# A change to a kernel

A Trainium2 kernel in raw Bass. Each change is traced through the code before it is run; then its result is given, and at the end why.

## The inputs

From the reference program:

~~~python
kernel_name = 'mk_vit_tower_d1_tok_img1024_r4_75a554'
~~~

The reference program's inputs, by name, type and shape:

~~~text
x: float32 [64, 3, 224, 224]
L0_tok_W: float32 [256, 768]
L0_tok_b: float32 [256]
L0_attn_qk: float32 [256, 256]
L0_attn_ov: float32 [256, 256]
L0_ffn_W_r: float32 [256, 256]
L0_ffn_W_k: float32 [256, 256]
L0_ffn_W_v: float32 [256, 256]
L0_ffn_mu_r: float32 [256]
L0_ffn_mu_k: float32 [256]
~~~

## The kernel

This version passes the check below.

~~~python
from contextlib import ExitStack
import concourse.bass as bass
from concourse import mybir
import numpy as np
F32 = mybir.dt.float32
F32R = mybir.dt.float32r
ALU = mybir.AluOpType
ACT = mybir.ActivationFunctionType
AX = mybir.AxisListType
N, CH, IMG, PS, D = 64, 3, 224, 16, 256
G = IMG // PS
T = G * G
TT = T // 2
PAIR = 2 * T
DC = D // 128
PIXELS = CH * PS * PS
PC = PIXELS // 128
PG = PC // 2
STEPS = N // 2
SCALE = 1.0 / 16.0
EPS = 1e-5
MASKED = -(2.0 ** 126)
UNROLL = 2
PEELED = 5
LOOPED = (STEPS - 2 - PEELED) // UNROLL * UNROLL
LAST = 3
class At:
    def __init__(self, off, base=None):
        self.off, self.base = off, base
    def __add__(self, k):
        return At(self.off + k, self.base)
    def times(self, k, c=0):
        return k * self.off + c if self.base is None else self.base * k + (k * self.off + c)
def due(count):
    return not isinstance(count, int) or count > 0
def live(s):
    if s.base is not None:
        return True, True, True, True, True
    k = s.off
    return k + 1 < STEPS, k < STEPS, 1 <= k <= STEPS, 2 <= k <= STEPS + 1, 3 <= k <= STEPS + 2
def block_kernel(nc, x, Wp, b, qk, ov, Wr, Wk, Wv, mu_r, mu_k, pos, out):
    with ExitStack() as ctx:
        def sb(name, shape, dt=F32):
            return ctx.enter_context(nc.sbuf_tensor(name, shape, dt))
        def ps(name):
            return ctx.enter_context(nc.psum_tensor(name, [128, 2, 512], F32))
        def sem(name):
            return ctx.enter_context(nc.semaphore(name))
        ident = sb("ident", [128, 128])
        mask_f = sb("mask_f", [TT, TT])
        ident_r = sb("ident_r", [TT, TT], F32R)
        mask_r = sb("mask_r", [TT, TT], F32R)
        minus_half = sb("minus_half", [TT, 4])
        bias = sb("bias", [128, DC])
        pos_s = sb("pos_s", [128, DC])
        mur = sb("mur", [128, DC])
        muk = sb("muk", [128, DC])
        raw_p = sb("raw_p", [128, PC, D])
        WpH, WpL = sb("WpH", [128, PC, D], F32R), sb("WpL", [128, PC, D], F32R)
        raw = [sb(f"raw_{n}", [128, DC, D]) for n in ("qk", "ov", "Wr", "Wk", "Wv")]
        qkH, qkL = sb("qkH", [128, DC, D], F32R), sb("qkL", [128, DC, D], F32R)
        ovH, ovL = sb("ovH", [128, DC, D], F32R), sb("ovL", [128, DC, D], F32R)
        WrH, WrL = sb("WrH", [128, DC, D], F32R), sb("WrL", [128, DC, D], F32R)
        WkH, WkL = sb("WkH", [128, DC, D], F32R), sb("WkL", [128, DC, D], F32R)
        WvH, WvL = sb("WvH", [128, DC, D], F32R), sb("WvL", [128, DC, D], F32R)
        mix_weights = list(zip(raw, (qkH, ovH, WrH, WkH, WvH), (qkL, ovL, WrL, WkL, WvL)))
        pix = [sb(f"pix{k}", [128, PC, PAIR]) for k in range(2)]
        patH, patL = sb("patH", [128, PC, PAIR], F32R), sb("patL", [128, PC, PAIR], F32R)
        hT = sb("hT", [128, DC, PAIR])
        h = [sb(f"h{k}", [TT, 4, D]) for k in range(2)]
        xn = [sb(f"xn{k}", [TT, 4, D]) for k in range(2)]
        xnTH, xnTL = sb("xnTH", [128, DC, PAIR], F32R), sb("xnTL", [128, DC, PAIR], F32R)
        qH, qL = sb("qH", [128, DC, PAIR], F32R), sb("qL", [128, DC, PAIR], F32R)
        P = sb("P", [TT, 2, 3 * TT])
        PT = sb("PT", [TT, 2, 3 * TT])
        aH, aL = sb("aH", [128, DC, PAIR], F32R), sb("aL", [128, DC, PAIR], F32R)
        h2 = [sb(f"h2_{k}", [TT, 4, D]) for k in range(2)]
        xn2 = sb("xn2", [TT, 4, D])
        x2T = sb("x2T", [128, DC, 2, T + 1])
        dif = sb("dif", [128, DC, PAIR])
        xr, xk = sb("xr", [128, DC, PAIR]), sb("xk", [128, DC, PAIR])
        xrH, xrL = sb("xrH", [128, DC, PAIR], F32R), sb("xrL", [128, DC, PAIR], F32R)
        xkH, xkL = sb("xkH", [128, DC, PAIR], F32R), sb("xkL", [128, DC, PAIR], F32R)
        kk = sb("kk", [128, DC, PAIR])
        kkH, kkL = sb("kkH", [128, DC, PAIR], F32R), sb("kkL", [128, DC, PAIR], F32R)
        gate = sb("gate", [128, DC, PAIR])
        res = [sb(f"res{k}", [TT, 4, D]) for k in range(2)]
        stat = {v: sb(f"stat{v}", [TT, 4, 6]) for v in "XY"}
        mean_gap = {v: sb(f"mean_gap{v}", [TT, 4]) for v in "XY"}
        neg_mean2 = {v: sb(f"neg_mean2{v}", [TT, 4]) for v in "XY"}
        m2_eps = {v: sb(f"m2_eps{v}", [TT, 4]) for v in "XY"}
        var_eps = {v: sb(f"var_eps{v}", [TT, 4]) for v in "XY"}
        neg_mean = {v: sb(f"neg_mean{v}", [TT, 4]) for v in "XY"}
        rstd = {v: sb(f"rstd{v}", [TT, 4]) for v in "XY"}
        shift = {v: sb(f"shift{v}", [TT, 4]) for v in "XY"}
        neg_max = sb("neg_max", [TT, 2, 2])
        exp_bias = sb("exp_bias", [TT, 2, 2])
        row_sum = sb("row_sum", [TT, 2, 2])
        row_inv = sb("row_inv", [TT, 2, 2])
        psX, psW, psY, psZ = ps("psX"), ps("psW"), ps("psY"), ps("psZ")
        s_wp = [sem(f"wp_loaded{g}") for g in range(PG)]
        s_first = [sem(f"first_pair_loaded{g}") for g in range(PG)]
        s_w = [sem(f"weight_loaded{n}") for n in range(5)]
        s_cols = sem("columns_loaded")
        s_z0 = sem("memsets")
        s_const = sem("pool_constants")
        s_round = sem("ident_and_mask_rounded")
        s_zero = sem("x2T_zeroed")
        s_bias = sem("bias_summed")
        s_wph, s_wpl = sem("wp_high"), sem("wp_low")
        s_wh, s_wl = sem("weights_high"), sem("weights_low")
        s_pix = [sem(f"pix_loaded{k}") for k in range(2)]
        s_zh, s_zl = sem("patches_high"), sem("patches_low")
        s_zl_pool = sem("patches_low_by_pool")
        s_zp, s_ze = sem("embed_pe"), sem("embedded")
        s_x1, s_x2, s_x3, s_x4, s_x5, s_x6, s_x7 = (sem(f"x{k}_pe") for k in range(1, 8))
        s_h = sem("h_in_token_layout")
        s_bn = {v: sem(f"bn{v}") for v in "XY"}
        s_parts = {v: sem(f"variance_parts{v}") for v in "XY"}
        s_var = {v: sem(f"var{v}") for v in "XY"}
        s_rstd = {v: sem(f"rstd_done{v}") for v in "XY"}
        s_shift = {v: sem(f"shift_done{v}") for v in "XY"}
        s_norm = {v: sem(f"normed{v}_by_scalar") for v in "XY"}
        s_norm_dve = {v: sem(f"normed{v}_by_vector") for v in "XY"}
        s_x2h, s_x2l = sem("xnT_high"), sem("xnT_low")
        s_x3h, s_x3l = sem("q_high"), sem("q_low")
        s_max, s_ebias, s_exp, s_inv, s_prob = (
            sem("neg_max_done"), sem("exp_bias_done"), sem("exp_done"), sem("inverse_done"), sem("probs"))
        s_pt = sem("probsT")
        s_x6h, s_x6l = sem("attended_high"), sem("attended_low")
        s_h2 = sem("h2_done")
        s_y2, s_y3r, s_y3k, s_y4, s_y5 = (sem(f"y{k}_pe") for k in ("2", "3r", "3k", "4", "5"))
        s_x2T, s_dif = sem("x2T_done"), sem("dif_done")
        s_xr, s_xk = sem("xr_done"), sem("xk_done")
        s_xrh, s_xkh, s_xrl, s_xkl = sem("xr_high"), sem("xk_high"), sem("xr_low"), sem("xk_low")
        s_tanh, s_relu, s_kk, s_kkh, s_kkl = (
            sem("tanh_done"), sem("relu_done"), sem("square_done"), sem("square_high"), sem("square_low"))
        s_gated, s_sum = sem("gated"), sem("result")
        s_out = [sem(f"stored{k}") for k in range(2)]
        block = ctx.enter_context(nc.Block())
        def schedule(eng, prologue, step):
            prologue()
            for s in range(PEELED):
                step(At(s), s)
            with eng.Fori(0, LOOPED, UNROLL) as base:
                for j in range(UNROLL):
                    step(At(PEELED + j, base), PEELED + j)
            for s in range(PEELED + LOOPED, STEPS + LAST):
                step(At(s), s)
        @block.sync
        def _(sp):
            def prologue():
                for g in range(PG):
                    sp.dma_start(pix[0][:, 2 * g:2 * g + 2, :], x[0, :, 2 * g:2 * g + 2, :]).then_inc(s_first[g], 16)
                sp.dma_start(pix[1][:], x[1]).then_inc(s_pix[1], 16)
            def step(s, k):
                Z, X, U, V, W = live(s)
                w = s + -3
                if s.base is not None or s.off + 2 < STEPS:
                    pair = (s + 2).times(1)
                    if s.base is not None:
                        pair = nc.s_assert_within(pair, 0, STEPS - 1, skip_runtime_bounds_check_because=
                                                  "the loop's last step is STEPS - 3")
                    sp.wait_ge(s_zp, s.times(DC, DC))
                    src = x[bass.ds(pair, 1)].rearrange("n p c t -> p (n c) t")
                    sp.dma_start(pix[k % 2][:], src).then_inc(s_pix[k % 2], 16)
                if W:
                    sp.wait_ge(s_sum, w.times(2, 2))
                    dst = out[bass.ds(w.times(1), 1)].rearrange("w t p d -> p (w t) d")
                    sp.dma_start(dst, res[(k - 3) % 2][:]).then_inc(s_out[(k - 3) % 2], 16)
            schedule(sp, prologue, step)
            for k in range(2):
                sp.wait_ge(s_out[k], 16 * (STEPS // 2))
        @block.gpsimd
        def _(pool):
            def prologue():
                pool.memset(ident[:], 0.0).then_inc(s_z0, 1)
                pool.memset(mask_f[:], 0.0).then_inc(s_z0, 1)
                pool.memset(minus_half[:], -0.5).then_inc(s_const, 1)
                pool.wait_ge(s_z0, 2)
                pool.affine_select(out=ident[:], in_=ident[:], compare_op=ALU.not_equal, fill=1.0,
                                   base=0, pattern=[[-1, 128]], channel_multiplier=1).then_inc(s_const, 1)
                pool.affine_select(out=mask_f[:], in_=mask_f[:], compare_op=ALU.is_ge, fill=MASKED,
                                   base=0, pattern=[[-1, TT]], channel_multiplier=1).then_inc(s_const, 1)
                pool.wait_ge(s_const, 3)
            def rstd_of(v, a):
                pool.wait_ge(s_var[v], a.times(1, 1))
                pool.tensor_tensor(rstd[v][:], var_eps[v][:], minus_half[:], ALU.pow).then_inc(s_rstd[v], 1)
                pool.wait_ge(s_rstd[v], a.times(1, 1))
                pool.wait_ge(s_parts[v], a.times(5, 5))
                pool.tensor_tensor(shift[v][:], neg_mean[v][:], rstd[v][:], ALU.mult).then_inc(s_shift[v], 1)
            def low(c, full, high, o):
                return pool.tensor_tensor(o[:, c, :], full[:, c, :], high[:, c, :].bitcast(F32), ALU.subtract)
            def step(s, k):
                Z, X, U, V, W = live(s)
                u, v, w, z = s + -1, s + -2, s + -3, s + 1
                if X:
                    rstd_of("X", s)
                if Z:
                    pool.wait_ge(s_zh, z.times(PG, 2))
                    pool.tensor_tensor(patL[:, 2:4, :], pix[(k + 1) % 2][:, 2:4, :],
                                       patH[:, 2:4, :].bitcast(F32), ALU.subtract).then_inc(s_zl_pool, 1)
                if U:
                    rstd_of("Y", u)
                if V and X:
                    for c in range(DC):
                        pool.wait_ge(s_kkh, v.times(DC, c + 1))
                        low(c, kk, kkH, kkL).then_inc(s_kkl, 1)
                if U and X:
                    for c in range(DC):
                        pool.wait_ge(s_xrh, u.times(DC, c + 1))
                        low(c, xr, xrH, xrL).then_inc(s_xrl, 1)
                if U:
                    for c in range(DC):
                        pool.wait_ge(s_xkh, u.times(DC, c + 1))
                        low(c, xk, xkH, xkL).then_inc(s_xkl, 1)
            schedule(pool, prologue, step)
        @block.scalar
        def _(act):
            def copy(o, i):
                return act.activation(o, i, ACT.Copy)
            def patches_high(k, g):
                return copy(patH[:, 2 * g:2 * g + 2, :], pix[k % 2][:, 2 * g:2 * g + 2, :])
            def tokens(z, m):
                read = z.times(2)
                if due(read):
                    act.wait_ge(s_x1, read)
                act.wait_ge(s_zp, z.times(DC, m + 1))
                act.activation(hT[:, m, :], psZ[:, m, 0:PAIR], ACT.Identity, bias=bias[:, m:m + 1]).then_inc(s_ze, 1)
            def normed(v, a, src, dst):
                act.wait_ge(s_shift[v], a.times(1, 1))
                for t in (0, 1):
                    act.activation(dst[:, t, :], src[:, t, :], ACT.Identity,
                                   bias=shift[v][:, t:t + 1], scale=rstd[v][:, t:t + 1]).then_inc(s_norm[v], 1)
            def highs(a, s_src, src, dst, s_done):
                for c in range(DC):
                    act.wait_ge(s_src, a.times(DC, c + 1))
                    copy(dst[:, c, :], src[:, c, 0:PAIR]).then_inc(s_done, 1)
            def weight_high(n):
                act.wait_ge(s_w[n], 16)
                copy(mix_weights[n][1][:], mix_weights[n][0][:]).then_inc(s_wh, 1)
            def prologue():
                for g in range(PG):
                    act.dma_start(raw_p[:, 2 * g:2 * g + 2, :], Wp[:, 2 * g:2 * g + 2, :]).then_inc(s_wp[g], 16)
                for dst, src in ((pos_s, pos), (bias, b), (mur, mu_r), (muk, mu_k)):
                    act.dma_start(dst[:], src).then_inc(s_cols, 16)
                for n, w in enumerate((qk, ov, Wr, Wk, Wv)):
                    act.dma_start(raw[n][:], w).then_inc(s_w[n], 16)
                for g in range(PG):
                    act.wait_ge(s_wp[g], 16)
                    copy(WpH[:, 2 * g:2 * g + 2, :], raw_p[:, 2 * g:2 * g + 2, :]).then_inc(s_wph, 1)
                    act.wait_ge(s_first[g], 16)
                    patches_high(0, g).then_inc(s_zh, 1)
                weight_high(0)
                act.wait_ge(s_bias, 1)
                for m in range(DC):
                    tokens(At(0), m)
            def step(s, k):
                Z, X, U, V, W = live(s)
                u, v, w, z = s + -1, s + -2, s + -3, s + 1
                def patch_group(g):
                    if Z:
                        if g == 0:
                            act.wait_ge(s_pix[(k + 1) % 2], z.times(8, 8 * ((k + 1) % 2)))
                            act.wait_ge(s_zp, z.times(DC))
                        patches_high(k + 1, g).then_inc(s_zh, 1)
                if U:
                    for i in range(2):
                        act.wait_ge(s_x5, u.times(2, i + 1))
                        copy(PT[:, i, :], psW[0:TT, i, 0:3 * TT]).then_inc(s_pt, 1)
                if X:
                    read = s.times(2, -2)
                    if due(read):
                        act.wait_ge(s_h2, read)
                    for j in range(2):
                        act.wait_ge(s_x1, s.times(2, j + 1))
                        copy(h[k % 2][:, 2 * j:2 * j + 2, :],
                             psX[0:TT, j, :].rearrange("p (t d) -> p t d", t=2)).then_inc(s_h, 1)
                if U:
                    highs(u, s_x6, psW, aH, s_x6h)
                patch_group(0)
                patch_group(1)
                if V:
                    for c in range(DC):
                        act.wait_ge(s_y3r, v.times(DC, c + 1))
                        act.activation(gate[:, c, :], psY[:, c, 0:PAIR], ACT.Tanh, scale=0.5).then_inc(s_tanh, 1)
                patch_group(2)
                if X:
                    normed("X", s, h[k % 2], xn[k % 2])
                if V:
                    for c in range(DC):
                        act.wait_ge(s_y3k, v.times(DC, c + 1))
                        act.activation(kk[:, c, :], psY[:, c, 0:PAIR], ACT.Relu).then_inc(s_relu, 1)
                if X:
                    highs(s, s_x2, psX, xnTH, s_x2h)
                if V:
                    highs(v, s_kk, kk, kkH, s_kkh)
                if U:
                    normed("Y", u, h2[(k - 1) % 2], xn2)
                if Z:
                    tokens(z, 0)
                if X:
                    highs(s, s_x3, psX, qH, s_x3h)
                if k == 0:
                    for n in range(1, 5):
                        weight_high(n)
                if U:
                    mixed = u.times(DC)
                    if due(mixed):
                        act.wait_ge(s_xk, mixed)
                    else:
                        act.wait_ge(s_zero, 1)
                    for c in range(DC):
                        act.wait_ge(s_y2, u.times(DC, c + 1))
                        copy(x2T[:, c, :, 1:T + 1],
                             psY[:, c, 0:PAIR].rearrange("p (i t) -> p i t", i=2)).then_inc(s_x2T, 1)
                    highs(u, s_xr, xr, xrH, s_xrh)
                    highs(u, s_xk, xk, xkH, s_xkh)
                if X:
                    act.wait_ge(s_ebias, s.times(1, 1))
                    for i in range(2):
                        for q in range(2):
                            lo, hi = (0, TT) if q == 0 else (TT, 3 * TT)
                            act.activation(P[:, i, lo:hi], psX[0:TT, i, lo:hi], ACT.Exp,
                                           bias=exp_bias[:, q, i:i + 1], scale=SCALE,
                                           accum_out=row_sum[:, q, i:i + 1]).then_inc(s_exp, 1)
                if Z:
                    tokens(z, 1)
            schedule(act, prologue, step)
        @block.vector
        def _(dve):
            def low(o, full, high):
                return dve.tensor_tensor(o, full, high.bitcast(F32), ALU.subtract)
            def patches_low(k, g):
                two = slice(2 * g, 2 * g + 2)
                return low(patL[:, two, :], pix[k % 2][:, two, :], patH[:, two, :])
            def statistics(v, a, src):
                for t in range(4):
                    if v == "X":
                        dve.wait_ge(s_h, a.times(2, t // 2 + 1))
                    else:
                        dve.wait_ge(s_h2, a.times(2, t // 2 + 1))
                    dve.bn_stats(stat[v][:, t, :], src[:, t, :]).then_inc(s_bn[v], 1)
                mean_e, m2_e, mean_o, m2_o = (stat[v][:, :, j] for j in (1, 2, 4, 5))
                dve.wait_ge(s_bn[v], a.times(4, 4))
                dve.tensor_tensor(mean_gap[v][:], mean_e, mean_o, ALU.subtract).then_inc(s_parts[v], 1)
                dve.scalar_tensor_tensor(neg_mean2[v][:], mean_e, -1.0, mean_o, ALU.mult, ALU.subtract
                                         ).then_inc(s_parts[v], 1)
                dve.scalar_tensor_tensor(m2_eps[v][:], m2_e, D * EPS, m2_o, ALU.add, ALU.add
                                         ).then_inc(s_parts[v], 1)
                dve.wait_ge(s_parts[v], a.times(5, 1))
                dve.scalar_tensor_tensor(mean_gap[v][:], mean_gap[v][:], 0.25, mean_gap[v][:], ALU.mult, ALU.mult
                                         ).then_inc(s_parts[v], 1)
                dve.wait_ge(s_parts[v], a.times(5, 2))
                dve.tensor_scalar_mul(neg_mean[v][:], neg_mean2[v][:], 0.5).then_inc(s_parts[v], 1)
                dve.wait_ge(s_parts[v], a.times(5, 4))
                dve.scalar_tensor_tensor(var_eps[v][:], m2_eps[v][:], 1.0 / D, mean_gap[v][:], ALU.mult, ALU.add
                                         ).then_inc(s_var[v], 1)
            def normed(v, a, src, dst):
                dve.wait_ge(s_shift[v], a.times(1, 1))
                for t in (2, 3):
                    dve.tensor_scalar(dst[:, t, :], src[:, t, :], rstd[v][:, t:t + 1], shift[v][:, t:t + 1],
                                      ALU.mult, ALU.add).then_inc(s_norm_dve[v], 1)
            def lows(a, s_high, src, high, dst, s_done):
                for c in range(DC):
                    dve.wait_ge(s_high, a.times(DC, c + 1))
                    low(dst[:, c, :], src[:, c, 0:PAIR], high[:, c, :]).then_inc(s_done, 1)
            def weight_low(n):
                dve.wait_ge(s_wh, n + 1)
                full, high, lo = mix_weights[n]
                low(lo[:], full[:], high[:]).then_inc(s_wl, 1)
            def prologue():
                dve.memset(x2T[:, :, :, 0:1], 0.0).then_inc(s_zero, 1)
                for g in range(PG):
                    two = slice(2 * g, 2 * g + 2)
                    dve.wait_ge(s_wph, g + 1)
                    low(WpL[:, two, :], raw_p[:, two, :], WpH[:, two, :]).then_inc(s_wpl, 1)
                    dve.wait_ge(s_zh, g + 1)
                    patches_low(0, g).then_inc(s_zl, 1)
                dve.wait_ge(s_cols, 16 * 4)
                dve.tensor_tensor(bias[:], bias[:], pos_s[:], ALU.add).then_inc(s_bias, 1)
                weight_low(0)
                dve.wait_ge(s_const, 3)
                dve.tensor_copy(ident_r[:], ident[0:TT, 0:TT]).then_inc(s_round, 1)
                dve.tensor_copy(mask_r[:], mask_f[:]).then_inc(s_round, 1)
            def step(s, k):
                Z, X, U, V, W = live(s)
                u, v, w, z = s + -1, s + -2, s + -3, s + 1
                def gated():
                    for c in range(DC):
                        dve.wait_ge(s_y4, v.times(DC, c + 1))
                        dve.scalar_tensor_tensor(gate[:, c, :], gate[:, c, :], 1.0, psY[:, c, 0:PAIR],
                                                 ALU.add, ALU.mult).then_inc(s_gated, 1)
                def patch_group(g):
                    if Z:
                        dve.wait_ge(s_zh, z.times(PG, g + 1))
                        patches_low(k + 1, g).then_inc(s_zl, 1)
                if W:
                    stored = w.times(8, -8 * ((k - 3) % 2))
                    if due(stored):
                        dve.wait_ge(s_out[(k - 3) % 2], stored)
                    for j in range(2):
                        two = slice(2 * j, 2 * j + 2)
                        dve.wait_ge(s_y5, w.times(2, j + 1))
                        dve.scalar_tensor_tensor(res[(k - 3) % 2][:, two, :],
                                                 psY[0:TT, j, :].rearrange("p (t d) -> p t d", t=2), 0.5,
                                                 h2[(k - 3) % 2][:, two, :], ALU.mult, ALU.add).then_inc(s_sum, 1)
                if X:
                    statistics("X", s, h[k % 2])
                if U:
                    lows(u, s_x6h, psW, aH, aL, s_x6l)
                patch_group(0)
                patch_group(2)
                if X:
                    normed("X", s, h[k % 2], xn[k % 2])
                if U:
                    read = u.times(2, -2)
                    if due(read):
                        dve.wait_ge(s_sum, read)
                    for j in range(2):
                        dve.wait_ge(s_x7, u.times(2, j + 1))
                        two = slice(2 * j, 2 * j + 2)
                        dve.tensor_tensor(h2[(k - 1) % 2][:, two, :],
                                          psW[0:TT, j, :].rearrange("p (t d) -> p t d", t=2),
                                          h[(k - 1) % 2][:, two, :], ALU.add).then_inc(s_h2, 1)
                    statistics("Y", u, h2[(k - 1) % 2])
                if V:
                    for c in range(DC):
                        dve.wait_ge(s_relu, v.times(DC, c + 1))
                        dve.tensor_tensor(kk[:, c, :], psY[:, c, 0:PAIR], kk[:, c, :], ALU.mult).then_inc(s_kk, 1)
                if V and not X:
                    for c in range(DC):
                        dve.wait_ge(s_kkh, v.times(DC, c + 1))
                        low(kkL[:, c, :], kk[:, c, :], kkH[:, c, :]).then_inc(s_kkl, 1)
                if X:
                    lows(s, s_x2h, psX, xnTH, xnTL, s_x2l)
                if U:
                    normed("Y", u, h2[(k - 1) % 2], xn2)
                if X:
                    lows(s, s_x3h, psX, qH, qL, s_x3l)
                if k == 0:
                    for n in range(1, 5):
                        weight_low(n)
                def mixed(c, mu, o):
                    return dve.scalar_tensor_tensor(o[:, c, :].rearrange("p (i t) -> p i t", i=2),
                                                    dif[:, c, :].rearrange("p (i t) -> p i t", i=2),
                                                    mu[:, c:c + 1], x2T[:, c, :, 0:T], ALU.mult, ALU.add)
                if U:
                    if due(u.times(DC)):
                        dve.wait_ge(s_xk, u.times(DC))
                    for c in range(DC):
                        dve.wait_ge(s_x2T, u.times(DC, c + 1))
                        dve.tensor_tensor(dif[:, c, :].rearrange("p (i t) -> p i t", i=2),
                                          x2T[:, c, :, 1:T + 1], x2T[:, c, :, 0:T], ALU.subtract).then_inc(s_dif, 1)
                    for c in range(DC):
                        dve.wait_ge(s_dif, u.times(DC, c + 1))
                        if due(u.times(DC)):
                            dve.wait_ge(s_xrl, u.times(DC))
                        mixed(c, mur, xr).then_inc(s_xr, 1)
                    for c in range(DC):
                        if due(u.times(DC)):
                            dve.wait_ge(s_xkl, u.times(DC))
                        mixed(c, muk, xk).then_inc(s_xk, 1)
                if U and not X:
                    for c in range(DC):
                        dve.wait_ge(s_xrh, u.times(DC, c + 1))
                        low(xrL[:, c, :], xr[:, c, :], xrH[:, c, :]).then_inc(s_xrl, 1)
                if X:
                    dve.wait_ge(s_x4, s.times(2, 2))
                    for q in range(2):
                        lo, hi = (0, TT) if q == 0 else (TT, 3 * TT)
                        dve.tensor_reduce(neg_max[:, q, :], psX[0:TT, :, lo:hi], axis=AX.X, op=ALU.max,
                                          negate=True).then_inc(s_max, 1)
                    dve.wait_ge(s_max, s.times(2, 2))
                    dve.tensor_scalar_mul(exp_bias[:], neg_max[:], SCALE).then_inc(s_ebias, 1)
                if X:
                    dve.wait_ge(s_exp, s.times(4, 4))
                    dve.reciprocal(row_inv[:], row_sum[:]).then_inc(s_inv, 1)
                    dve.wait_ge(s_inv, s.times(1, 1))
                    for i in range(2):
                        for q in range(2):
                            lo, hi = (0, TT) if q == 0 else (TT, 3 * TT)
                            dve.tensor_scalar_mul(P[:, i, lo:hi], P[:, i, lo:hi],
                                                  row_inv[:, q, i:i + 1]).then_inc(s_prob, 1)
                if V:
                    gated()
            schedule(dve, prologue, step)
        @block.tensor
        def _(pe):
            def three_pass(o, left, right, first=True, last=True):
                (lh, ll), (rh, rl) = left, right
                pe.matmul(o, lh, rh, start=first, stop=False)
                pe.matmul(o, lh, rl, start=False, stop=False)
                return pe.matmul(o, ll, rh, start=False, stop=last)
            def to_d(a, o, weights, data, s_ready, s_done):
                (wh, wl), (dh, dl) = weights, data
                for m in range(DC):
                    e = slice(m * 128, (m + 1) * 128)
                    for c in range(DC):
                        if m == 0:
                            pe.wait_ge(s_ready, a.times(DC, c + 1))
                        mm = three_pass(o[:, m, 0:PAIR], (wh[:, c, e], wl[:, c, e]), (dh[:, c, :], dl[:, c, :]),
                                        c == 0, c == DC - 1)
                    mm.then_inc(s_done, 1)
            def to_tokens(a, o, weights, data, s_ready, s_done):
                (wh, wl), (dh, dl) = weights, data
                for t in range(4):
                    ts = slice(t * TT, (t + 1) * TT)
                    for c in range(DC):
                        if t == 0:
                            pe.wait_ge(s_ready, a.times(DC, c + 1))
                        mm = three_pass(o[0:TT, t // 2, (t % 2) * D:(t % 2 + 1) * D], (dh[:, c, ts], dl[:, c, ts]),
                                        (wh[:, c, :], wl[:, c, :]), c == 0, c == DC - 1)
                    if t % 2 == 1:
                        mm.then_inc(s_done, 1)
            def turned(o, src, s_done):
                for c in range(DC):
                    for t in range(4):
                        mm = pe.transpose(o[:, c, t * TT:(t + 1) * TT], src[:, t, c * 128:(c + 1) * 128],
                                          ident[0:TT, 0:TT])
                    mm.then_inc(s_done, 1)
            def turned_back(o, src, s_done):
                for t in range(4):
                    for c in range(DC):
                        mm = pe.transpose(o[0:TT, t // 2, (t % 2) * D + c * 128:(t % 2) * D + (c + 1) * 128],
                                          src[:, c, t * TT:(t + 1) * TT], ident[:])
                    if t % 2 == 1:
                        mm.then_inc(s_done, 1)
            def embed(z, m, chunks):
                e = slice(m * 128, (m + 1) * 128)
                for c in chunks:
                    if c == 0:
                        left = z.times(DC, m - 1)
                        if due(left):
                            pe.wait_ge(s_ze, left)
                    if m == 0 and c in (0, 4) and due(z.times(1)):
                        pe.wait_ge(s_zl, z.times(2, c // 4 + 2))
                    if m == 0 and c == 2 and due(z.times(1)):
                        pe.wait_ge(s_zl_pool, z.times(1))
                    mm = three_pass(psZ[:, m, 0:PAIR], (WpH[:, c, e], WpL[:, c, e]),
                                    (patH[:, c, :], patL[:, c, :]), c == 0, c == PC - 1)
                    if c == PC - 1:
                        mm.then_inc(s_zp, 1)
            def prologue():
                for g in range(PG):
                    pe.wait_ge(s_wpl, g + 1)
                    pe.wait_ge(s_zl, g + 1)
                    for m in range(DC):
                        embed(At(0), m, (2 * g, 2 * g + 1))
            def step(s, k):
                Z, X, U, V, W = live(s)
                u, v, w, z = s + -1, s + -2, s + -3, s + 1
                if k == 0:
                    pe.wait_ge(s_const, 3)
                if U:
                    if due(u.times(2)):
                        pe.wait_ge(s_h2, u.times(2))
                    for i in range(2):
                        pe.wait_ge(s_prob, u.times(4, 2 * i + 2))
                        for j in range(3):
                            mm = pe.transpose(psW[0:TT, i, j * TT:(j + 1) * TT], P[:, i, j * TT:(j + 1) * TT],
                                              ident[0:TT, 0:TT])
                        mm.then_inc(s_x5, 1)
                if X:
                    pe.wait_ge(s_ze, s.times(DC, DC))
                    if due(s.times(4)):
                        pe.wait_ge(s_exp, s.times(4))
                    turned_back(psX, hT, s_x1)
                if W:
                    pe.wait_ge(s_gated, w.times(DC, DC))
                    turned_back(psY, gate, s_y5)
                if k == 1:
                    pe.wait_ge(s_wl, 5)
                if U:
                    pe.wait_ge(s_pt, u.times(2, 2))
                    values = xn[(k - 1) % 2]
                    for m in range(DC):
                        e = slice(m * 128, (m + 1) * 128)
                        for i in range(2):
                            pe.matmul(psW[:, m, i * T:(i + 1) * T], values[:, 2 * i, e], PT[:, i, 0:T],
                                      start=True, stop=False)
                            mm = pe.matmul(psW[:, m, i * T + TT:(i + 1) * T], values[:, 2 * i + 1, e],
                                           PT[:, i, T:3 * TT], start=False, stop=True)
                        mm.then_inc(s_x6, 1)
                if V:
                    if due(v.times(2)):
                        pe.wait_ge(s_sum, v.times(2))
                    to_d(v, psY, (WrH, WrL), (xrH, xrL), s_xrl, s_y3r)
                if k == 1:
                    embed(z, 0, range(PC))
                if U:
                    to_tokens(u, psW, (ovH, ovL), (aH, aL), s_x6l, s_x7)
                if V:
                    pe.wait_ge(s_tanh, v.times(2, 2))
                    to_d(v, psY, (WkH, WkL), (xkH, xkL), s_xkl, s_y3k)
                if Z and k == 0:
                    embed(z, 0, range(PC))
                if X:
                    pe.wait_ge(s_norm["X"], s.times(2, 2))
                    pe.wait_ge(s_norm_dve["X"], s.times(2, 2))
                    turned(psX, xn[k % 2], s_x2)
                if Z and k > 1:
                    embed(z, 0, range(PC))
                if k == 0:
                    embed(z, 1, (0, 1))
                if X:
                    if k == 0:
                        pe.wait_ge(s_wl, 1)
                    to_d(s, psX, (qkH, qkL), (xnTH, xnTL), s_x2l, s_x3)
                if U:
                    pe.wait_ge(s_norm["Y"], u.times(2, 2))
                    pe.wait_ge(s_norm_dve["Y"], u.times(2, 2))
                    if V:
                        pe.wait_ge(s_kk, v.times(2, 2))
                    turned(psY, xn2, s_y2)
                if Z:
                    embed(z, 1, (2,) if k == 0 else (0, 1))
                if X:
                    if k == 0:
                        pe.wait_ge(s_round, 2)
                    pe.wait_ge(s_x3l, s.times(DC, DC))
                    for i in range(2):
                        for q in range(2):
                            qs = slice(i * T + q * TT, i * T + (q + 1) * TT)
                            ks = slice(i * T, i * T + (q + 1) * TT)
                            o = psX[0:TT, i, (0 if q == 0 else TT):(TT if q == 0 else 3 * TT)]
                            for c in range(DC):
                                three_pass(o, (qH[:, c, qs], qL[:, c, qs]), (xnTH[:, c, ks], xnTL[:, c, ks]),
                                           c == 0, False)
                            mm = pe.matmul(o[:, q * TT:(q + 1) * TT], ident_r[:], mask_r[:], start=False, stop=True)
                        mm.then_inc(s_x4, 1)
                if Z:
                    embed(z, 1, range(3 if k == 0 else 2, PC))
                if V:
                    if U:
                        pe.wait_ge(s_x2T, u.times(DC, DC))
                    to_d(v, psY, (WvH, WvL), (kkH, kkL), s_kkl, s_y4)
            schedule(pe, prologue, step)
def position_columns():
    d = D // 2
    e = np.float32(2.0) * np.arange(d, dtype=np.float32) / np.float32(d)
    w = np.power(10000.0, e.astype(np.float64)).astype(np.float32).astype(np.float64)
    pos = np.stack([np.sin(w), np.cos(w)], axis=1).reshape(-1).astype(np.float32)
    return np.ascontiguousarray(pos.reshape(DC, 128).T)
def patches_of(x):
    p = x.reshape(STEPS, 2, CH, G, PS, G, PS).transpose(0, 2, 4, 6, 1, 3, 5).reshape(STEPS, PC, 128, PAIR)
    return np.ascontiguousarray(p.transpose(0, 2, 1, 3))
def chunked(w):
    return np.ascontiguousarray(w.reshape(-1, 128, w.shape[1]).transpose(1, 0, 2))
_INS = ["x", "L0_tok_W", "L0_tok_b", "L0_attn_qk", "L0_attn_ov", "L0_ffn_W_r", "L0_ffn_W_k", "L0_ffn_W_v",
        "L0_ffn_mu_r", "L0_ffn_mu_k"]
def kernel(**inputs):
    import concourse.bacc as bacc
    from concourse.bass_utils import run_bass_kernel_spmd
    nc = bacc.Bacc("TRN2", target_bir_lowering=False, num_devices=1)
    arrays = {f"in_{name}": np.asarray(inputs[name]) for name in _INS}
    arrays["in_x"] = patches_of(arrays["in_x"])
    w = arrays["in_L0_tok_W"].reshape(D, PS, PS, CH).transpose(3, 1, 2, 0).reshape(PIXELS, D)
    arrays["in_L0_tok_W"] = chunked(w)
    for name in ("L0_attn_qk", "L0_attn_ov"):
        arrays[f"in_{name}"] = chunked(arrays[f"in_{name}"])
    for name in ("L0_ffn_W_r", "L0_ffn_W_k", "L0_ffn_W_v"):
        arrays[f"in_{name}"] = chunked(arrays[f"in_{name}"].T)
    for name in ("L0_tok_b", "L0_ffn_mu_r", "L0_ffn_mu_k"):
        arrays[f"in_{name}"] = np.ascontiguousarray(arrays[f"in_{name}"].reshape(DC, 128).T)
    arrays["in_pos"] = position_columns()
    args = [nc.dram_tensor(n, a.shape, mybir.dt.from_np(a.dtype), kind="ExternalInput").ap()
            for n, a in arrays.items()]
    args.append(nc.dram_tensor("out", (STEPS, 4, TT, D), F32, kind="ExternalOutput").ap())
    block_kernel(nc, *args)
    r = run_bass_kernel_spmd(nc, [arrays], core_ids=[0])
    return r.results[0]["out"].reshape(N, T, D)
~~~

## The check

Each version is built for the chip and then run in the instruction-level simulator with its race detector on. The run must end, and the outputs must be finite and agree with the reference within bounds. A version can fail by a data race, a semaphore race, a deadlock, NaN or inf, wrong values, a read of memory that it has not written, or a refusal by the build. The simulator fills memory that was never written with NaN and refuses most reads of bytes that still belong to an earlier tile.

## Change 1, to the kernel above

~~~diff
--- before.py
+++ after.py
@@ -23,6 +23,7 @@
 UNROLL = 2
 PEELED = 5
 LOOPED = (STEPS - 2 - PEELED) // UNROLL * UNROLL
+WARM_UP = 40
 LAST = 3
 class At:
     def __init__(self, off, base=None):
@@ -38,6 +39,8 @@
         return True, True, True, True, True
     k = s.off
     return k + 1 < STEPS, k < STEPS, 1 <= k <= STEPS, 2 <= k <= STEPS + 1, 3 <= k <= STEPS + 2
+def mixes(X, xr, xk):
+    return (xr, xk) if X else (xk, xr)
 def block_kernel(nc, x, Wp, b, qk, ov, Wr, Wk, Wv, mu_r, mu_k, pos, out):
     with ExitStack() as ctx:
         def sb(name, shape, dt=F32):
@@ -47,9 +50,9 @@
         def sem(name):
             return ctx.enter_context(nc.semaphore(name))
         ident = sb("ident", [128, 128])
-        mask_f = sb("mask_f", [TT, TT])
+        mask_f = sb("mask_f", [TT, 2, TT])
         ident_r = sb("ident_r", [TT, TT], F32R)
-        mask_r = sb("mask_r", [TT, TT], F32R)
+        mask_r = sb("mask_r", [TT, 2, TT], F32R)
         minus_half = sb("minus_half", [TT, 4])
         bias = sb("bias", [128, DC])
         pos_s = sb("pos_s", [128, DC])
@@ -152,6 +155,7 @@
             def prologue():
                 for g in range(PG):
                     sp.dma_start(pix[0][:, 2 * g:2 * g + 2, :], x[0, :, 2 * g:2 * g + 2, :]).then_inc(s_first[g], 16)
+                sp.wait_ge(s_first[PG - 1], 16)
                 sp.dma_start(pix[1][:], x[1]).then_inc(s_pix[1], 16)
             def step(s, k):
                 Z, X, U, V, W = live(s)
@@ -181,8 +185,13 @@
                 pool.affine_select(out=ident[:], in_=ident[:], compare_op=ALU.not_equal, fill=1.0,
                                    base=0, pattern=[[-1, 128]], channel_multiplier=1).then_inc(s_const, 1)
                 pool.affine_select(out=mask_f[:], in_=mask_f[:], compare_op=ALU.is_ge, fill=MASKED,
-                                   base=0, pattern=[[-1, TT]], channel_multiplier=1).then_inc(s_const, 1)
+                                   base=0, pattern=[[0, 2], [-1, TT]], channel_multiplier=1).then_inc(s_const, 1)
                 pool.wait_ge(s_const, 3)
+                patches_low(At(0), 0)
+            def patches_low(z, k):
+                pool.wait_ge(s_zh, z.times(PG, 2))
+                pool.tensor_tensor(patL[:, 2:4, :], pix[k % 2][:, 2:4, :], patH[:, 2:4, :].bitcast(F32),
+                                   ALU.subtract).then_inc(s_zl_pool, 1)
             def rstd_of(v, a):
                 pool.wait_ge(s_var[v], a.times(1, 1))
                 pool.tensor_tensor(rstd[v][:], var_eps[v][:], minus_half[:], ALU.pow).then_inc(s_rstd[v], 1)
@@ -197,20 +206,18 @@
                 if X:
                     rstd_of("X", s)
                 if Z:
-                    pool.wait_ge(s_zh, z.times(PG, 2))
-                    pool.tensor_tensor(patL[:, 2:4, :], pix[(k + 1) % 2][:, 2:4, :],
-                                       patH[:, 2:4, :].bitcast(F32), ALU.subtract).then_inc(s_zl_pool, 1)
+                    patches_low(z, k + 1)
                 if U:
                     rstd_of("Y", u)
                 if V and X:
                     for c in range(DC):
                         pool.wait_ge(s_kkh, v.times(DC, c + 1))
                         low(c, kk, kkH, kkL).then_inc(s_kkl, 1)
-                if U and X:
+                if U:
                     for c in range(DC):
                         pool.wait_ge(s_xrh, u.times(DC, c + 1))
                         low(c, xr, xrH, xrL).then_inc(s_xrl, 1)
-                if U:
+                if U and X:
                     for c in range(DC):
                         pool.wait_ge(s_xkh, u.times(DC, c + 1))
                         low(c, xk, xkH, xkL).then_inc(s_xkl, 1)
@@ -244,17 +251,20 @@
                     act.dma_start(raw_p[:, 2 * g:2 * g + 2, :], Wp[:, 2 * g:2 * g + 2, :]).then_inc(s_wp[g], 16)
                 for dst, src in ((pos_s, pos), (bias, b), (mur, mu_r), (muk, mu_k)):
                     act.dma_start(dst[:], src).then_inc(s_cols, 16)
-                for n, w in enumerate((qk, ov, Wr, Wk, Wv)):
-                    act.dma_start(raw[n][:], w).then_inc(s_w[n], 16)
+                act.wait_ge(s_const, 3)
+                copy(ident_r[:], ident[0:TT, 0:TT]).then_inc(s_round, 1)
+                copy(mask_r[:], mask_f[:]).then_inc(s_round, 1)
                 for g in range(PG):
                     act.wait_ge(s_wp[g], 16)
                     copy(WpH[:, 2 * g:2 * g + 2, :], raw_p[:, 2 * g:2 * g + 2, :]).then_inc(s_wph, 1)
                     act.wait_ge(s_first[g], 16)
                     patches_high(0, g).then_inc(s_zh, 1)
-                weight_high(0)
+                for n, w in enumerate((qk, ov, Wr, Wk, Wv)):
+                    act.dma_start(raw[n][:], w).then_inc(s_w[n], 16)
                 act.wait_ge(s_bias, 1)
                 for m in range(DC):
                     tokens(At(0), m)
+                weight_high(0)
             def step(s, k):
                 Z, X, U, V, W = live(s)
                 u, v, w, z = s + -1, s + -2, s + -3, s + 1
@@ -280,10 +290,12 @@
                     highs(u, s_x6, psW, aH, s_x6h)
                 patch_group(0)
                 patch_group(1)
-                if V:
+                def tanh(bank):
                     for c in range(DC):
                         act.wait_ge(s_y3r, v.times(DC, c + 1))
-                        act.activation(gate[:, c, :], psY[:, c, 0:PAIR], ACT.Tanh, scale=0.5).then_inc(s_tanh, 1)
+                        act.activation(gate[:, c, :], bank[:, c, 0:PAIR], ACT.Tanh, scale=0.5).then_inc(s_tanh, 1)
+                if V and k != STEPS + 1:
+                    tanh(psY)
                 patch_group(2)
                 if X:
                     normed("X", s, h[k % 2], xn[k % 2])
@@ -295,6 +307,8 @@
                     highs(s, s_x2, psX, xnTH, s_x2h)
                 if V:
                     highs(v, s_kk, kk, kkH, s_kkh)
+                if k == STEPS + 1:
+                    tanh(psW)
                 if U:
                     normed("Y", u, h2[(k - 1) % 2], xn2)
                 if Z:
@@ -314,8 +328,8 @@
                         act.wait_ge(s_y2, u.times(DC, c + 1))
                         copy(x2T[:, c, :, 1:T + 1],
                              psY[:, c, 0:PAIR].rearrange("p (i t) -> p i t", i=2)).then_inc(s_x2T, 1)
-                    highs(u, s_xr, xr, xrH, s_xrh)
-                    highs(u, s_xk, xk, xkH, s_xkh)
+                    for mix in mixes(X, (s_xr, xr, xrH, s_xrh), (s_xk, xk, xkH, s_xkh)):
+                        highs(u, *mix)
                 if X:
                     act.wait_ge(s_ebias, s.times(1, 1))
                     for i in range(2):
@@ -375,14 +389,12 @@
                     two = slice(2 * g, 2 * g + 2)
                     dve.wait_ge(s_wph, g + 1)
                     low(WpL[:, two, :], raw_p[:, two, :], WpH[:, two, :]).then_inc(s_wpl, 1)
-                    dve.wait_ge(s_zh, g + 1)
-                    patches_low(0, g).then_inc(s_zl, 1)
+                    if g != 1:
+                        dve.wait_ge(s_zh, g + 1)
+                        patches_low(0, g).then_inc(s_zl, 1)
                 dve.wait_ge(s_cols, 16 * 4)
                 dve.tensor_tensor(bias[:], bias[:], pos_s[:], ALU.add).then_inc(s_bias, 1)
                 weight_low(0)
-                dve.wait_ge(s_const, 3)
-                dve.tensor_copy(ident_r[:], ident[0:TT, 0:TT]).then_inc(s_round, 1)
-                dve.tensor_copy(mask_r[:], mask_f[:]).then_inc(s_round, 1)
             def step(s, k):
                 Z, X, U, V, W = live(s)
                 u, v, w, z = s + -1, s + -2, s + -3, s + 1
@@ -452,19 +464,17 @@
                         dve.wait_ge(s_x2T, u.times(DC, c + 1))
                         dve.tensor_tensor(dif[:, c, :].rearrange("p (i t) -> p i t", i=2),
                                           x2T[:, c, :, 1:T + 1], x2T[:, c, :, 0:T], ALU.subtract).then_inc(s_dif, 1)
-                    for c in range(DC):
-                        dve.wait_ge(s_dif, u.times(DC, c + 1))
-                        if due(u.times(DC)):
-                            dve.wait_ge(s_xrl, u.times(DC))
-                        mixed(c, mur, xr).then_inc(s_xr, 1)
-                    for c in range(DC):
-                        if due(u.times(DC)):
-                            dve.wait_ge(s_xkl, u.times(DC))
-                        mixed(c, muk, xk).then_inc(s_xk, 1)
+                    if due(u.times(DC)):
+                        dve.wait_ge(s_xrl, u.times(DC))
+                        dve.wait_ge(s_xkl, u.times(DC))
+                    for mu, o, s_done in mixes(X, (mur, xr, s_xr), (muk, xk, s_xk)):
+                        for c in range(DC):
+                            dve.wait_ge(s_dif, u.times(DC, c + 1))
+                            mixed(c, mu, o).then_inc(s_done, 1)
                 if U and not X:
                     for c in range(DC):
-                        dve.wait_ge(s_xrh, u.times(DC, c + 1))
-                        low(xrL[:, c, :], xr[:, c, :], xrH[:, c, :]).then_inc(s_xrl, 1)
+                        dve.wait_ge(s_xkh, u.times(DC, c + 1))
+                        low(xkL[:, c, :], xk[:, c, :], xkH[:, c, :]).then_inc(s_xkl, 1)
                 if X:
                     dve.wait_ge(s_x4, s.times(2, 2))
                     for q in range(2):
@@ -533,25 +543,25 @@
                         left = z.times(DC, m - 1)
                         if due(left):
                             pe.wait_ge(s_ze, left)
-                    if m == 0 and c in (0, 4) and due(z.times(1)):
-                        pe.wait_ge(s_zl, z.times(2, c // 4 + 2))
-                    if m == 0 and c == 2 and due(z.times(1)):
-                        pe.wait_ge(s_zl_pool, z.times(1))
+                    if m == 0 and c in (0, 4):
+                        pe.wait_ge(s_zl, z.times(2, c // 4 + 1))
+                    if m == 0 and c == 2:
+                        pe.wait_ge(s_zl_pool, z.times(1, 1))
                     mm = three_pass(psZ[:, m, 0:PAIR], (WpH[:, c, e], WpL[:, c, e]),
                                     (patH[:, c, :], patL[:, c, :]), c == 0, c == PC - 1)
                     if c == PC - 1:
                         mm.then_inc(s_zp, 1)
             def prologue():
+                pe.wait_ge(s_const, 3)
+                for n in range(WARM_UP):
+                    pe.transpose(psX[:, 0, 0:128], ident[:], ident[:])
                 for g in range(PG):
                     pe.wait_ge(s_wpl, g + 1)
-                    pe.wait_ge(s_zl, g + 1)
                     for m in range(DC):
                         embed(At(0), m, (2 * g, 2 * g + 1))
             def step(s, k):
                 Z, X, U, V, W = live(s)
                 u, v, w, z = s + -1, s + -2, s + -3, s + 1
-                if k == 0:
-                    pe.wait_ge(s_const, 3)
                 if U:
                     if due(u.times(2)):
                         pe.wait_ge(s_h2, u.times(2))
@@ -582,7 +592,7 @@
                             mm = pe.matmul(psW[:, m, i * T + TT:(i + 1) * T], values[:, 2 * i + 1, e],
                                            PT[:, i, T:3 * TT], start=False, stop=True)
                         mm.then_inc(s_x6, 1)
-                if V:
+                if V and k != STEPS + 1:
                     if due(v.times(2)):
                         pe.wait_ge(s_sum, v.times(2))
                     to_d(v, psY, (WrH, WrL), (xrH, xrL), s_xrl, s_y3r)
@@ -591,8 +601,14 @@
                 if U:
                     to_tokens(u, psW, (ovH, ovL), (aH, aL), s_x6l, s_x7)
                 if V:
-                    pe.wait_ge(s_tanh, v.times(2, 2))
+                    if k != STEPS + 1:
+                        pe.wait_ge(s_tanh, v.times(2, 2))
+                    else:
+                        pe.wait_ge(s_sum, v.times(2))
                     to_d(v, psY, (WkH, WkL), (xkH, xkL), s_xkl, s_y3k)
+                if k == STEPS + 1:
+                    pe.wait_ge(s_h2, 2 * STEPS)
+                    to_d(v, psW, (WrH, WrL), (xrH, xrL), s_xrl, s_y3r)
                 if Z and k == 0:
                     embed(z, 0, range(PC))
                 if X:
@@ -626,9 +642,9 @@
                             o = psX[0:TT, i, (0 if q == 0 else TT):(TT if q == 0 else 3 * TT)]
                             for c in range(DC):
                                 three_pass(o, (qH[:, c, qs], qL[:, c, qs]), (xnTH[:, c, ks], xnTL[:, c, ks]),
-                                           c == 0, False)
-                            mm = pe.matmul(o[:, q * TT:(q + 1) * TT], ident_r[:], mask_r[:], start=False, stop=True)
-                        mm.then_inc(s_x4, 1)
+                                           q == 0 and c == 0, False)
+                        last_keys = psX[0:TT, i, 0:4 * TT].rearrange("p (q t) -> p q t", q=2)[:, :, 0:TT]
+                        pe.matmul(last_keys, ident_r[:], mask_r[:], start=False, stop=True).then_inc(s_x4, 1)
                 if Z:
                     embed(z, 1, range(3 if k == 0 else 2, PC))
                 if V:
~~~

### Trace

1. The diff, in order.
- `WARM_UP` and `mixes` are added.
- `mask_f`/`mask_r` become [98,2,98].
- sync waits on `s_first[2]` before loading `pix[1]`.
- The mask's `affine_select` gets pattern `[[0,2],[-1,98]]`.
- Pool takes group 1 of the first `patL`, plus the `xr` lows at step 32; `xk` lows at step 32 go to Vector.
- Scalar rounds `ident_r` and `mask_r`, issues the weight loads later, and moves `weight_high(0)` after `tokens`.
- Scalar's tanh at step 33 reads `psW` and comes after `highs(v, s_kk, ...)`.
- Highs and mixes swap order at step 32.
- Vector drops group 1 and the rounding, and regroups its `s_xrl`/`s_xkl` waits.
- PE has new `s_zl`/`s_zl_pool` thresholds, 40 warm-up transposes into `psX`, a reordered step 33, and one mask matmul per image with a single start.

2. Sizes: TT=98, T=196, PAIR=392, PC=6, PG=3, DC=2, STEPS=32, LOOPED=24. Peeled steps are 0..4 and 29..34, and the loop uses k=5,6. `k == STEPS + 1` is therefore only step 33, where U and X are false, V is true (v=31) and W is true (w=30).

3. Mask. Does `last_keys` hit the old columns? `psX[0:98, i, 0:392]` split with q=2 gives rows of 196, and `[:, :, 0:98]` gives columns 0..97 and 196..293. The old q=0 mask sat on 0..97. The old q=1 output began at 98 and its mask at 98+98=196, through 293. Same columns; the innermost run is 98 and the moving size is 196.

4. Start flags. Only q=0, c=0 starts. By the Trainium skill's PSUM page, that start clears the written bits of the whole bank in the quadrants touched; 98 partitions touch all four. q=1's first pass at 98..293 finds clear bits and overwrites, then accumulates. The last matmul adds where bits are set. Values agree, and `s_x4` still rises by 2 per step.

5. Constants. Pool memsets both slices of `mask_f` and raises `s_const` to 3. Scalar waits for 3 before both copies, and PE waits `s_round` 2. PE's warm-up reads `ident` after `s_const` 3 and writes bank 0 of `psX`. Nobody reads it before `turned_back` at step 0, a later write by the same in-order engine.

6. First patches. `s_zl` gets 1 (g=0) and 2 (g=2) in the prologue. PE waits 1 at c=0 and 2 at c=4; for z=1 it waits 3 and 4, for z=31 it waits 63 and 64. Pool gives `s_zl_pool`=1 after `s_zh`>=2, and PE waits z+1. Reloading `pix[0]` needs `s_zp`>=2, which follows Pool's read through `s_zl_pool`. These counts match.

7. Does the prologue deadlock? Scalar's `tokens` needs `s_bias` and `s_zp`. Vector raises all `s_wpl` and `s_bias` before blocking in `weight_low(0)` on `s_wh`. PE's embed, behind the prologue's wait for `s_const` 3, needs only `s_wpl`, `s_zl` and `s_zl_pool`. Scalar then reaches `weight_high(0)`, whose DMA it has already issued. No cycle.

8. Mixes. At step 31 the order is xr then xk, so `s_xk`>=62 still covers every read of `x2T` before Scalar rewrites it at step 32. At step 32 Vector waits `s_xrl`>=62 and `s_xkl`>=62, does xk, then xr. Vector's own increments of `s_xkl` to 63 and 64 come after Pool's 62 was observed, so no wait is met by mixed sources. `xkH`/`xkL` overwrites follow `s_y3k` through Scalar's relu; `xrH`/`xrL` follow `s_y3r` through tanh at step 32.

9. PE at step 33: waits `s_gated`>=62, `turned_back(psY, gate)`, waits `s_sum`>=62, Wk into `psY` (`s_y3k` 63, 64), waits `s_h2`>=64, Wr into `psW` (`s_y3r` 63, 64), then Wv into `psY` gated by `s_kkl` 63, 64, raising `s_y4`. `psW` was last read by Vector's h2 add, covered by `s_h2`>=64. The banks themselves are ordered.

10. Is tanh ordered before its consumer? The consumer is Vector's `gated()`: `dve.wait_ge(s_y4, v.times(DC, c + 1))`, then `scalar_tensor_tensor(gate, gate, 1.0, psY, ...)`. It never waits on `s_tanh`. At steps up to 32, PE does `pe.wait_ge(s_tanh, v.times(2, 2))` before Wk, and Wv and `s_y4` come later, so `s_y4` carried the tanh.

11. At step 33 that wait stands under `if k != STEPS + 1` and is replaced by `s_sum`. Does another path carry it? Scalar's order is relu (`s_relu` 63, 64), `highs(v, s_kk, kk, kkH, s_kkh)` (63, 64), then `tanh(psW)`. Vector waits `s_kkh` 63, 64 and raises `s_kkl`; PE waits on these. They all stem from Scalar instructions before the tanh. `s_y3r` runs from PE to Scalar only. Tanh's increments of `s_tanh` to 63 and 64 have no waiter.

12. So Scalar's write of `gate[:, 0, :]`, enabled by `s_y3r`>=63, and Vector's read and write of the same bytes, enabled by `s_y4`>=63, have no ordering path; the same holds for c=1. Twelve Wv matmuls per half probably give tanh time to finish, so values may come out right, but that is timing rather than order. The Trainium skill's overview says engines run independently and synchronise only through semaphores.

13. Other step 33 places: relu's overwrite of `kk` follows `s_kkl`>=62 through PE. Tanh's overwrite of `gate` follows `turned_back`, because `s_y3r` comes after it in PE order. Wv over `psY` follows Vector's product reads through `s_kkl`. No hang: tanh needs only Wr, which needs `s_xrl` 64 from Pool and `s_h2` 64.

14. Weighing: masks, counts, start flags and the prologue all close. The one open place is `gate` at step 33, unordered on every schedule. The forecast is a report from the race detector on `gate` between Scalar's tanh and Vector's `gated()`, rather than wrong numbers.

Verdict before the run: it fails with a data race (chance of passing: 5 in 100).

### Result

The version failed with a data race.

~~~text
RaceCondition: Single-core race (core 0)
READ(gate) without proper synchronization with prior op WRITE(gate) which is Activation instruction #1141, but this READ is only synchronized with Activation instructions through #1140.
Prior Instruction I-1167 : ACT Activation wait:S[y3r_pe]>=63 out=[dt.float32@gate_set:[[784, 128], [1, 392]]] in=[dt.float32@psW_set:[[1024, 128], [1, 392]], 0, 0.5, 0] func=ActivationFunctionType.Tanh  update:S[tanh_done]++1
Current Instruction I-2295 : DVE TensorScalarPtr wait:S[y4_pe]>=63 out=[dt.float32@gate_set:[[784, 128], [1, 392]]] in=[dt.float32@gate_set:[[784, 128], [1, 392]], 1, dt.float32@psY_set:[[1024, 128], [1, 392]]] op0=AluOpType.add reverse0=False op1=AluOpType.mult reverse1=False apply_transpose=False is_tensor_scalar_addr=False is_scalar_tensor_tensor=True is_tensor_tensor_scan=False negate_second_output=False  update:S[gated]++1
~~~

## Trying a fix

Steps 10 to 12 of the trace found this fault. The message's write is Scalar's tanh on `gate` (`y3r_pe`>=63, reading `psW`), Activation #1141; the read is Vector's `gated()` behind `y4_pe`>=63, which covers Activation only through #1140.

~~~diff
--- before.py
+++ after.py
@@ -401,4 +401,6 @@
                 def gated():
                     for c in range(DC):
+                        if k == STEPS + 1:
+                            dve.wait_ge(s_tanh, v.times(DC, c + 1))
                         dve.wait_ge(s_y4, v.times(DC, c + 1))
                         dve.scalar_tensor_tensor(gate[:, c, :], gate[:, c, :], 1.0, psY[:, c, 0:PAIR],
~~~

At step 33 Vector now waits for `s_tanh` 63 and 64 before its two reads of `gate`, matching tanh's increments for v=31. Tanh needs Wr, `s_xrl` 64 and `s_h2` 64, none of which comes after `gated()`, so no cycle forms. Earlier steps keep PE's wait. At step 34 PE reads `gate` behind `s_gated` 64, which now also follows tanh. A second hidden fault there or in the values is the remaining risk, and it looks small. Chance of passing: 93 in 100.

The patched version passed the check.

The run confirms the cure in the simulator; the patched version was not run on a chip. The added wait orders both halves of `gate` behind the two tanh instructions at step 33 alone. It gives up no part of the change, only the freedom of Vector's products to start before tanh ends, which the data forbids. The other hunks passed together, and no run tested one alone.

## Why change 1 failed

The deciding rule comes from the message, and the Trainium skill's overview agrees: engines synchronise only through semaphores, and unsynchronised access is a real hazard. Before the change two paths protected `gate` at step 33: PE's `pe.wait_ge(s_tanh, v.times(2, 2))` stood ahead of Wk and Wv, and Scalar ran tanh before relu in its in-order queue, so Vector's `s_relu` waits, which stand before `gated()`, came after tanh too. The change dropped the first and, by moving tanh behind relu and `highs(v, s_kk, kk, kkH, s_kkh)`, took away the second. A chip could read an old `gate` or have its product overwritten by tanh; this is not run.

The trace in hindsight. Steps 10 to 12 decided it, and the cause is the one the message reports.

Step 12 is false in "Twelve Wv matmuls per half": `to_d` issues 2 chunks times 3 passes, 6 per half and 12 for both halves. Its guess that tanh probably finishes in time rested on that count and is not run. The finding does not depend on it.

Step 13 is false in "only": in program order Wr also stands behind Wk, which waits for `s_sum` and `s_xkl`, and tanh stands behind relu and the `kk` highs, which wait for `s_y3k` and `s_kk`. Vector raises its part of these before `gated()`, so the finding of no hang holds.

The failing run settles the missing order on `gate`. The patched version passed the check with only the added wait, so in the simulator the masks, start flags, prologue and moved lows raise no fault.

To carry over. When one step of a pipeline drops or moves a wait on another engine, or moves the producer within its own engine's order, list every consumer that relied on the old order indirectly. Check that at least one wait the consumer still stands behind, directly or through other engines, can be met only after the producer has completed, not merely after earlier instructions of the producer's engine.
